# A change to a kernel

A Trainium2 kernel in raw Bass. Each change is traced through the code before it is run; then its result is given, and at the end why.

## The inputs

From the reference program:

~~~python
kernel_name = 'mk_gnn_resnorm_d2_gnn_r64_693cf9'
~~~

The reference program's inputs, by name, type and shape:

~~~text
x: float32 [100000, 64]
src: int32 [50000]
dst: int32 [50000]
edge_type_64: int32 [50000]
edge_weight1: float32 [50000, 1]
L0_gnn_W1l: float32 [64, 64]
L0_gnn_b1l: float32 [64]
L0_gnn_W1r: float32 [64, 64]
L0_gnn_g1: float32 [64]
L0_gnn_beta1: float32 [64]
L0_gnn_W2l: float32 [64, 64]
L0_gnn_b2l: float32 [64]
L0_gnn_W2r: float32 [64, 64]
L0_gnn_g2: float32 [64]
L0_gnn_beta2: float32 [64]
L1_gnn_basis: float32 [64, 64, 64]
L1_gnn_comp: float32 [64, 64]
L1_gnn_bias: float32 [64]
L1_gnn_res_w: float32 [64, 64]
L1_gnn_res_b: float32 [64]
L1_gnn_gamma: float32 [64]
L1_gnn_beta: float32 [64]
~~~

## The kernel

This version passes the check below. Parts that the changes do not touch are left out, as marked.

~~~python
import concourse.bass as bass
from concourse import mybir
from contextlib import ExitStack
N = 100000
E = 50000
D = 64
R = 64
B = 64
EPS = 1e-5
P = 128
TILES = -(-E // (8 * P)) * 8
LAST_TILE = E // P
LAST_ROWS = E - LAST_TILE * P
BLOCKS = 4
TB = TILES // BLOCKS
SUPERS = TILES // 8
HALF = P // 2
RTILES = -(-(E // HALF + R) // 16) * 8
HB = -(-2 * RTILES // P)
RSUPERS = RTILES // 8
RTB = RTILES // BLOCKS
J = 16
CH = P * J
# ... lines 24 to 29 stand in the diff
assert TROWS >= DUMP + 2 * P
fp32 = mybir.dt.float32
bf16 = mybir.dt.bfloat16
i32 = mybir.dt.int32
ALU = mybir.AluOpType
ACT = mybir.ActivationFunctionType
AX = mybir.AxisListType
ds = bass.ds
VECS = ["b1", "g1", "be1", "b2", "g2", "be2", "bias", "res_b", "gamma", "beta"]
class Scope:
    def __init__(self, nc, tag):
        self.nc, self.tag, self.stack, self.sems = nc, tag, ExitStack(), []
    def sb(self, name, shape, dt=fp32):
        return self.stack.enter_context(self.nc.sbuf_tensor(f"{self.tag}_{name}", shape, dt))
    def ps(self, name, shape, dt=fp32):
        return self.stack.enter_context(self.nc.psum_tensor(f"{self.tag}_{name}", shape, dt))
    def sem(self, name):
        self.sems.append(self.nc.alloc_semaphore(f"{self.tag}_{name}"))
        return self.sems[-1]
    def block(self):
        return self.stack.enter_context(self.nc.Block())
    def __enter__(self):
        return self
    def __exit__(self, *error):
        self.stack.close()
        if self.sems:
            self.nc.clear_and_free_semaphores(self.sems)
            self.nc.all_engine_barrier()
        return False
def tile_rows(tensor, first, count, partitions=P, each=J):
    return tensor[ds(first, count), :].rearrange("(p j) d -> p (j d)", j=each)
def bc(ap, shape, axis):
    return ap.unsqueeze(axis).to_broadcast(shape)
class Chain:
    def __init__(self, eng, sem):
        self.eng, self.sem, self.n = eng, sem, 0
    def __call__(self, ins):
        self.n += 1
        ins.then_inc(self.sem, 1)
        self.eng.wait_ge(self.sem, self.n)
class Persistent:
    def __init__(self, s):
        self.ident = s.sb("ident", [P, P])
        self.onesf = s.sb("onesf", [P, P])
        self.onesb = s.sb("onesb", [P, P], bf16)
        self.before = s.sb("before", [P, 2, 2 * P])
# ... lines 76 to 84 left out
        self.wst1 = s.sb("wst1", [P, D])
        self.wst2 = s.sb("wst2", [P, D])
        self.wblk = s.sb("wblk", [P, 4, P])
        self.gcols = s.sb("gcols", [P, 4])
# ... lines 89 to 95 stand in the diff
        self.dcol2 = s.sb("dcol2", [P, RTILES])
        self.ddump2 = s.sb("ddump2", [P, RTILES])
        self.wcol2 = s.sb("wcol2", [P, RTILES])
        self.wrow = s.sb("wrow", [1, RTILES], i32)
    def vec(self, name):
        return self.vecs[:, VECS.index(name), :]
# ... lines 102 to 106 left out
def setup_phase(nc, g, sort, io, dr, t1_filled):
    s = Scope(nc, "su")
    with s:
# ... lines 110 to 116 left out
        wrel = s.sb("wrel", [R, D * D])
# ... lines 118 to 131 left out
        htype = s.sb("htype", [P, HB])
# ... lines 133 to 150 left out
        stored = s.sem("stored")
# ... lines 152 to 157 left out
        def _(sp):
            sp.wait_ge(rows_padded, 4)
            full = 3 * TB * P
# ... lines 161 to 214 left out
        def _(pe):
# ... lines 216 to 238 left out
            for b in range(SUPERS):
                last = nc.tensor.matmul(ps_count[:, :, :], g.onesb[:, :], sort.onehot[:, 8 * b:8 * b + 8, :],
# ... lines 241 to 253 left out
        def _(dve):
            step = Chain(dve, dve_steps)
# ... lines 256 to 270 left out
            nc.vector.tensor_scalar(cent[:, :], g.ident[0:D, 0:D], -1.0 / D, None, ALU.add).then_inc(centering_made, 1)
            for h in range(2):
                half = slice(h * D, (h + 1) * D)
# ... lines 274 to 284 left out
            for q in range(4):
                t = slice(q * TB, (q + 1) * TB)
                nc.vector.tensor_tensor(sort.onehot[:, t, :], bc(g.iota_rel[:, :], [P, TB, R], 1),
                                        bc(tcol[:, t], [P, TB, R], 2), ALU.is_equal).then_inc(onehot_made, 1)
# ... lines 289 to 300 left out
            nc.vector.tensor_copy(g.biases[:, :, :], bc(g.vec("bias"), [P, J, D], 1))
# ... lines 302 to 304 left out
            step(nc.vector.tensor_scalar(halves_i[:, :], count_i[:, :], 6, None, ALU.arith_shift_right))
            step(nc.vector.tensor_scalar(halves_f[:, :], halves_i[:, :], 1.0, None, ALU.max))
            step(nc.vector.tensor_tensor_scan(hend[:, :], g.onesf[:, 0:R], halves_f[:, :], 0.0, ALU.mult, ALU.add))
            step(nc.vector.tensor_tensor(sort.base[:, :], hend[:, :], halves_f[:, :], ALU.subtract))
            step(nc.vector.tensor_scalar(sort.base[:, :], sort.base[:, :], float(HALF), None, ALU.mult))
            step(nc.vector.tensor_tensor(cmp[:, :, :], bc(g.iota_half[:, :], [P, HB, R], 2),
                                         bc(hend[:, :], [P, HB, R], 1), ALU.is_ge))
            step(nc.vector.tensor_reduce(htype[:, :], cmp[:, :, :], AX.X, ALU.add))
# ... lines 313 to 320 stand in the diff
        XD = 0 if relation else D
        xg = s.sb("xg", [P, 4, 2, D + 2 * XD])
        xb = s.sb("xb", [P, 2, 2, P]) if relation else None
        gidx = s.sb("gidx", [P, 4, 2], i32)
# ... lines 325 to 335 left out
        lf = s.sb("lf", [P, J * D])
# ... lines 337 to 348 left out
        ps_t = s.ps("ps_t", [P, 512])
# ... lines 350 to 367 left out
        turned = s.sem("turned")
# ... lines 369 to 371 left out
        lin_stored = s.sem("lin_stored")
        filled = s.sem("filled")
        ranked, rank_used, summed, masked = s.sem("ranked"), s.sem("rank_used"), s.sem("summed"), s.sem("masked")
        placed, last_steps = s.sem("placed"), s.sem("last_steps")
        xr_loaded, xc_summed, xc_meaned = s.sem("xr_loaded"), s.sem("xc_summed"), s.sem("xc_meaned")
        xc_scaled, xc_ready, xc_stored = s.sem("xc_scaled"), s.sem("xc_ready"), s.sem("xc_stored")
# ... lines 378 to 384 stand in the diff
                if b - a == 1:
                    body(a, a)
                else:
                    with eng.Fori(a, b) as c:
                        body(c, a)
        def parts(at):
            return 0 if not 0 <= at < CHUNKS else PLAST if at == CHUNKS - 1 else P
# ... lines 392 to 394 left out
        def _(sp):
# ... lines 396 to 400 left out
            def load_weights(grp, q, old):
# ... lines 402 to 406 left out
                for i in range(2):
                    sp.dma_start(wslot[:, q, i, :], wrel[ds(rows[i], 2 * D), :]).then_inc(w_loaded[q], 16)
# ... lines 409 to 412 left out
            def body(c, at):
                for q in range(4):
# ... lines 415 to 418 left out
                    if q == 1 and fill is not None and parts(at):
                        sp.dma_start(tile_rows(fill[0], c * CH, CH), fill[1]).then_inc(filled, 16)
            over_supers(sp, body)
            if fill is not None:
                sp.wait_ge(filled, 16 * CHUNKS)
        @block.gpsimd
        def _(pool):
            def gather(c, q, used):
# ... lines 427 to 432 left out
                pool.sem_inc(pool_tick, 1)
# ... lines 434 to 439 left out
            if table_filled is not None:
                pool.wait_ge(table_filled, 16 * CHUNKS)
# ... lines 442 to 461 left out
        def _(dve):
# ... lines 463 to 468 left out
            def select(c, q, used):
# ... lines 470 to 480 left out
                for i in range(2):
                    col = ds(2 * grp + i, 1)
                    last = nc.vector.scalar_tensor_tensor(dup[:, q, i, :], drow[:, q, :], dcol[:, col],
                                                          g.before[:, i, :], ALU.is_equal, ALU.mult)
                last.then_inc(select_ready, 1)
            def place(c, h):
# ... lines 487 to 490 left out
                nc.vector.tensor_tensor(work[:, :, :], ps_r[:, 0:4, :], bc(sort.base[:, :], [P, 4, R], 1),
                                        ALU.add).then_inc(summed, 1)
                dve.wait_ge(summed, b + 1)
                nc.vector.tensor_tensor(sort.base[:, :], sort.base[:, :], ps_r[:, 4, :],
                                        ALU.add).then_inc(rank_used, 1)
                nc.vector.tensor_tensor(work[:, :, :], work[:, :, :], sort.onehot[:, ds(4 * b, 4), :],
                                        ALU.mult).then_inc(masked, 1)
                dve.wait_ge(masked, b + 1)
                nc.vector.tensor_reduce(sort.pos[:, ds(4 * b, 4)], work[:, :, :], AX.X, ALU.add).then_inc(placed, 1)
            def add_other(c, at):
# ... lines 501 to 505 left out
                nc.vector.tensor_tensor(xs[0:n, :], xr[0:n, :], xf[0:n, :, :].rearrange("p a b -> p (a b)"),
                                        ALU.add).then_inc(xc_summed, 1)
            def means(c, at):
                n = parts(at)
                dve.wait_ge(xc_summed, c + 1)
                nc.vector.tensor_reduce(xmean[0:n, :], xs[0:n, :].rearrange("p (j d) -> p j d", d=D), AX.X,
                                        ALU.add).then_inc(xc_meaned, 1)
                dve.wait_ge(xc_meaned, c + 1)
                nc.vector.tensor_scalar(xmean[0:n, :], xmean[0:n, :], 1.0 / D, None, ALU.mult).then_inc(xc_scaled, 1)
            def subtract_means(c, at):
# ... lines 516 to 518 left out
                nc.vector.tensor_tensor(x3, x3, bc(xmean[0:n, :], [n, J, D], 2), ALU.subtract).then_inc(xc_ready, 1)
# ... lines 520 to 522 left out
            def body(c, at):
                for q in range(4):
# ... lines 525 to 535 left out
                    nc.vector.scalar_tensor_tensor(first[:, q, :], ps_d[:, :], 1.0,
                                                   ddump[:, cols], ALU.min, ALU.mult).then_inc(dups_read, 1)
# ... lines 538 to 540 left out
                    nc.vector.tensor_tensor(sidx[:, q, :], first[:, q, :], dcol[:, cols],
                                            ALU.add).then_inc(sidx_ready, 1)
                    if sort and q in (1, 3):
                        place(c, q // 2)
                    if x0 is not None and q == 0 and parts(at - 1):
                        subtract_means(c - 1, at - 1)
                    if x0 is not None and q == 2 and parts(at):
                        add_other(c, at)
                    if x0 is not None and q == 3 and parts(at):
                        means(c, at)
# ... lines 551 to 560 stand in the diff
            if x0 is not None:
                subtract_means(CHUNKS - 1, CHUNKS - 1)
            if sort:
                dve.wait_ge(placed, 2 * SUPERS)
                step = Chain(dve, last_steps)
                step(nc.vector.tensor_copy(pos_i[:, :], sort.pos[:, :]))
                step(nc.vector.tensor_scalar(tile_i[:, :], pos_i[:, :], 7, None, ALU.arith_shift_right))
# ... lines 568 to 571 left out
        def _(pe):
            def rank(c, h):
# ... lines 574 to 581 left out
                for k in range(4):
                    last = nc.tensor.matmul(ps_r[:, 4, :], g.onesb[:, :], sort.onehot[:, ds(4 * b + k, 1), :],
                                            start=(k == 0), stop=(k == 3))
                last.then_inc(ranked, 1)
            def body(c, at):
                for q in range(4):
# ... lines 588 to 594 left out
                    for j in range(2):
                        for i in range(2):
                            last = nc.tensor.matmul(ps_d[:, j:j + 1],
                                                    dup[:, q, i, j * P:(j + 1) * P], g.onesb[:, 0:1],
                                                    start=(i == 0), stop=(i == 1))
                    last.then_inc(dups_counted, 1)
# ... lines 601 to 614 left out
                    for i in range(2):
                        last = nc.tensor.matmul(ps_z[a][:, i if relation else 0, :],
# ... lines 617 to 619 left out
                    last.then_inc(z_ready, 1)
                    n = parts(at)
                    if n and q < 2:
# ... lines 623 to 626 left out
                        for k in range(4):
                            last = nc.tensor.transpose(ps_t[:, k * n:(k + 1) * n], xf[0:n, 4 * q + k, :],
                                                       g.ident[0:n, 0:n])
                        last.then_inc(turned, 1)
                    if n and q >= 2:
# ... lines 632 to 635 left out
                        for k in range(4):
                            last = nc.tensor.matmul(ps_l[0:n, k * P:(k + 1) * P], xt[:, h, k * n:(k + 1) * n],
                                                    wblk, start=True, stop=True)
                        last.then_inc(lin_ready, 1)
# ... lines 640 to 642 left out
                    for j in range(2):
                        for i in range(Z):
                            last = nc.tensor.matmul(ps_o[a][:, j * width:j * width + D],
# ... lines 646 to 648 left out
                    last.then_inc(out_ready, 1)
            over_supers(pe, body)
        @block.scalar
        def _(act):
            def spread_rows(c, q, old):
# ... lines 654 to 658 left out
                for h in range(2):
                    rows = slice(h * HALF, (h + 1) * HALF)
                    last = nc.scalar.copy(xb[rows, a, :, h * D:(h + 1) * D], xg[rows, q, :, :])
                last.then_inc(spread, 1)
# ... lines 663 to 665 left out
            def load_other(c, at):
                act.dma_start(xr[0:parts(at), :], chunk(x0, c, at)).then_inc(xr_loaded, 16)
            def store_sums(c, at):
                act.dma_start(chunk(xc_out, c, at), xs[0:parts(at), :]).then_inc(xc_stored, 16)
# ... lines 670 to 674 left out
            def body(c, at):
                for q in range(4):
# ... lines 677 to 684 left out
                    nc.scalar.copy(zs[:, a, :, :], ps_z[a][:, :, :]).then_inc(z_copied, 1)
                    n = parts(at)
                    if n and q < 2:
                        act.wait_ge(turned, 2 * c + q + 1)
                        if at > 0:
                            act.wait_ge(lin_ready, 2 * c + q - 1)
                        nc.scalar.copy(xt[:, q, 0:4 * n], ps_t[:, 0:4 * n]).then_inc(turned_copied, 1)
                    act.wait_ge(out_ready, grp + 1)
                    if at > 0:
# ... lines 694 to 700 stand in the diff
                        act.wait_ge(xc_ready, c)
                        store_sums(c - 1, at - 1)
                    if q == 2 and parts(at + 1):
                        if x0 is not None:
                            act.wait_ge(xc_summed, c + 1)
                        act.wait_ge(turned, 2 * c + 2)
                        load_rows(c + 1, at + 1)
                    if q == 3 and x0 is not None and parts(at + 1):
                        act.wait_ge(xc_summed, c + 1)
                        load_other(c + 1, at + 1)
            over_supers(act, body)
# ... lines 712 to 739 stand in the diff
    def __init__(self, nc, g, s, table, first_tile):
        self.nc, self.g, self.table, self.first_tile = nc, g, table, first_tile
        self.idx = s.sb("rec_idx", [P, DEEP, 4], i32)
        self.val = s.sb("rec_val", [P, DEEP, 4, 4])
# ... lines 744 to 749 left out
    def stage(self, eng):
        def run(c, j, n, age):
            if age >= DEEP:
                eng.wait_ge(self.landed[j], self.done(c, j))
            cols = ds(4 * c + self.first_tile, 4)
            self.nc.vector.tensor_copy(self.idx[:, j, :], self.g.posidx[:, cols])
            self.nc.vector.tensor_copy(self.val[:, j, :, :], self.g.rec[:, cols, :]).then_inc(self.staged, 1)
        return run
    def done(self, c, j):
        return 64 * ((c - j) // DEEP) if isinstance(c, int) else 16 * (c - j)
    def scatter(self, pool):
        def run(c, j, n, age):
            pool.wait_ge(self.staged, c + 1)
            pool.sem_inc(self.tick, 1)
# ... lines 764 to 775 left out
def norm_phase1(nc, g, table, lin, h_out, recs):
    s = Scope(nc, "n1")
    with s:
        W = J * (D + 1)
        tin = s.sb("tin", [P, DEEP, W])
        rin = s.sb("rin", [P, DEEP, J * D])
        a = s.sb("a", [P, DEEP, J * D])
        sq = s.sb("sq", [P, 2, J * D])
# ... lines 784 to 787 left out
        ps_t = [s.ps(f"ps_t{k}", [P, J // 2, P]) for k in range(2)]
# ... lines 789 to 791 left out
        stored = [s.sem(f"stored{j}") for j in range(DEEP)]
        d1, inverted, divided, summed = s.sem("deg_max"), s.sem("inverted"), s.sem("divided"), s.sem("summed")
        squared, reduced, rooted = s.sem("squared"), s.sem("reduced"), s.sem("rooted")
        rsigma, scaled = s.sem("rsigma"), s.sem("scaled")
        turned, clipped, back, h_ready = s.sem("turned"), s.sem("clipped"), s.sem("back"), s.sem("h_ready")
        block = s.block()
        @block.sync
        def _(sp):
            def load(c, j, n, age):
                if age >= DEEP:
                    sp.wait_ge(summed, c - DEEP + 1)
                sp.dma_start(tin[0:n, j, :], tile_rows(table, c * CH, n * J)).then_inc(loaded[j], 16)
                sp.dma_start(rin[0:n, j, :], tile_rows(lin, c * CH, n * J)).then_inc(loaded[j], 16)
            def store(c, j, n, age):
                sp.wait_ge(h_ready, c + 1)
                sp.dma_start(tile_rows(h_out, c * CH, n * J), out[0:n, j, :]).then_inc(stored[j], 16)
# ... lines 808 to 828 left out
            def variance(c, j, n, age):
                dve.wait_ge(squared, c + 1)
                nc.vector.tensor_reduce(var[0:n, j, :], wide(sq[:, j % 2, :], n), AX.X, ALU.add).then_inc(reduced, 1)
            def invert_root(c, j, n, age):
                dve.wait_ge(rooted, c + 1)
                nc.vector.reciprocal(var[0:n, j, :], var[0:n, j, :]).then_inc(rsigma, 1)
            def scale(c, j, n, age):
                dve.wait_ge(rsigma, c + 1)
                a3 = wide(a[:, j, :], n)
                nc.vector.tensor_tensor(a3, a3, bc(var[0:n, j, :], [n, J, D], 2), ALU.mult).then_inc(scaled, 1)
# ... lines 839 to 860 left out
            def square(c, j, n, age):
                act.wait_ge(summed, c + 1)
                if age >= 2:
                    act.wait_ge(reduced, c - 1)
                nc.scalar.activation(sq[0:n, j % 2, :], a[0:n, j, :], ACT.Square).then_inc(squared, 1)
# ... lines 866 to 869 left out
            def clip(c, j, n, age):
                act.wait_ge(turned, c + 1)
                if age >= 2:
                    act.wait_ge(back, c - 1)
                nc.scalar.activation(ht[:, j % 2, :, 0:n], ps_t[j % 2][:, :, 0:n], ACT.Relu, bias=g.gcols[:, 1:2],
                                     scale=g.gcols[:, 0:1]).then_inc(clipped, 1)
# ... lines 876 to 886 left out
def full(c, j, each):
    return each * ((c - j) // DEEP + 1) if isinstance(c, int) else each // DEEP * (c - j) + each
def norm_phase2(nc, g, table, lin, xc, x1_out, recs):
    s = Scope(nc, "n2")
    with s:
        W = J * D
        tin = s.sb("tin", [P, DEEP, W])
        rin = s.sb("rin", [P, DEEP, W])
        xin = s.sb("xin", [P, DEEP, W])
        a = s.sb("a", [P, DEEP, W])
        sq = s.sb("sq", [P, 2, W])
# ... lines 898 to 902 left out
        ps_t = [s.ps(f"ps_t{k}", [P, J // 2, P]) for k in range(2)]
# ... lines 904 to 906 left out
        x_loaded = [s.sem(f"x_loaded{j}") for j in range(DEEP)]
        stored = [s.sem(f"stored{j}") for j in range(DEEP)]
        divided, summed, squared, reduced = s.sem("divided"), s.sem("summed"), s.sem("squared"), s.sem("reduced")
        rooted, rsigma, scaled = s.sem("rooted"), s.sem("rsigma"), s.sem("scaled")
        turned, clipped, back, joined = s.sem("turned"), s.sem("clipped"), s.sem("back"), s.sem("joined")
# ... lines 912 to 916 left out
            def load(c, j, n, age):
                if age >= DEEP:
                    sp.wait_ge(summed, c - DEEP + 1)
                sp.dma_start(tin[0:n, j, :], tile_rows(table, c * CH, n * J)).then_inc(loaded[j], 16)
                sp.dma_start(rin[0:n, j, :], tile_rows(lin, c * CH, n * J)).then_inc(loaded[j], 16)
# ... lines 922 to 925 left out
            def store(c, j, n, age):
                sp.wait_ge(out_ready, c + 1)
                sp.dma_start(tile_rows(x1_out, c * CH, n * J), out[0:n, j, :]).then_inc(stored[j], 16)
# ... lines 929 to 946 left out
            def variance(c, j, n, age):
                dve.wait_ge(squared, c + 1)
                nc.vector.tensor_reduce(var[0:n, j, :], wide(sq[:, j % 2, :], n), AX.X, ALU.add).then_inc(reduced, 1)
            def invert_root(c, j, n, age):
                dve.wait_ge(rooted, c + 1)
                nc.vector.reciprocal(var[0:n, j, :], var[0:n, j, :]).then_inc(rsigma, 1)
            def scale(c, j, n, age):
                dve.wait_ge(rsigma, c + 1)
                a3 = wide(a[:, j, :], n)
                nc.vector.tensor_tensor(a3, a3, bc(var[0:n, j, :], [n, J, D], 2), ALU.mult).then_inc(scaled, 1)
            def join(c, j, n, age):
                dve.wait_ge(back, c + 1)
                dve.wait_ge(x_loaded[j], full(c, j, 16))
                if age >= DEEP:
                    dve.wait_ge(stored[j], full(c, j, 16) - 16)
                nc.vector.tensor_tensor(out[0:n, j, :].rearrange("p (k b) -> p k b", b=P), ps_h[j % 2][0:n, :, :],
                                        xin[0:n, j, :].rearrange("p (k b) -> p k b", b=P),
                                        ALU.add).then_inc(joined, 1)
# ... lines 965 to 978 left out
        def _(pe):
            def turn(c, j, n, age):
# ... lines 981 to 983 left out
                for k in range(J // 2):
                    last = nc.tensor.transpose(ps_t[j % 2][:, k, 0:n], a[0:n, j, k * P:(k + 1) * P],
                                               g.ident[0:n, 0:n])
                last.then_inc(turned, 1)
            def turn_back(c, j, n, age):
# ... lines 989 to 991 left out
                for k in range(J // 2):
                    last = nc.tensor.matmul(ps_h[j % 2][0:n, k, :], ht[:, j % 2, k, 0:n], g.wblk[:, 3, :],
# ... lines 994 to 997 left out
        def _(act):
            def square(c, j, n, age):
                act.wait_ge(summed, c + 1)
                if age >= 2:
                    act.wait_ge(reduced, c - 1)
                nc.scalar.activation(sq[0:n, j % 2, :], a[0:n, j, :], ACT.Square).then_inc(squared, 1)
            def root(c, j, n, age):
                act.wait_ge(reduced, c + 1)
                nc.scalar.activation(var[0:n, j, :], var[0:n, j, :], ACT.Sqrt, bias=g.eps[0:n, :],
                                     scale=1.0 / D).then_inc(rooted, 1)
            def clip(c, j, n, age):
                act.wait_ge(turned, c + 1)
                if age >= 2:
                    act.wait_ge(back, c - 1)
                nc.scalar.activation(ht[:, j % 2, :, 0:n], ps_t[j % 2][:, :, 0:n], ACT.Relu, bias=g.gcols[:, 3:4],
                                     scale=g.gcols[:, 2:3]).then_inc(clipped, 1)
            def square2(c, j, n, age):
                act.wait_ge(joined, c + 1)
                if age >= 2:
                    act.wait_ge(reduced2, c - 1)
                nc.scalar.activation(sq2[0:n, j % 2, :], out[0:n, j, :], ACT.Square).then_inc(squared2, 1)
            def root2(c, j, n, age):
                act.wait_ge(reduced2, c + 1)
                nc.scalar.activation(var2[0:n, j, :], var2[0:n, j, :], ACT.Sqrt, bias=g.eps[0:n, :],
                                     scale=1.0 / D).then_inc(rooted2, 1)
            over_chunks(act, [(root2, 5), (root, 2), (clip, 3), (square, 1), (square2, 4)])
def reload_phase(nc, g, recs, dst2, type_rows):
    s = Scope(nc, "re")
    with s:
        rec = s.sb("rec", [P, RTILES, 4])
        htype = s.sb("htype", [1, RTILES, 2], i32)
        rows = s.sb("rows", [RTB, BLOCKS, P])
        ps_rows = s.ps("ps_rows", [RTB, BLOCKS, P])
        types_loaded = s.sem("types_loaded")
        loaded, turned, copied, stored = s.sem("loaded"), s.sem("turned"), s.sem("copied"), s.sem("stored")
        steps = s.sem("steps")
        block = s.block()
        @block.sync
        def _(sp):
            sp.dma_start(rec[:, :, :].rearrange("p t f -> p (t f)"),
                         recs.rearrange("(p t) f -> p (t f)", p=P)).then_inc(loaded, 16)
            sp.dma_start(htype[:, :, :].rearrange("p t h -> p (t h)"),
                         type_rows[0:2 * RTILES].unsqueeze(0)).then_inc(types_loaded, 16)
            sp.wait_ge(copied, 1)
            sp.dma_start(dst2.rearrange("(b r p) -> r b p", b=BLOCKS, p=P), rows[:, :, :]).then_inc(stored, 16)
            sp.wait_ge(stored, 16)
        @block.vector
        def _(dve):
            dve.wait_ge(loaded, 16)
            nc.vector.tensor_copy(g.dcol2[:, :], rec[:, :, 1]).then_inc(steps, 1)
            nc.vector.tensor_copy(g.srcidx2[:, :], rec[:, :, 0])
            nc.vector.tensor_copy(g.wcol2[:, :], rec[:, :, 2])
            dve.wait_ge(types_loaded, 16)
            nc.vector.tensor_copy(g.wrow[:, :], htype[:, :, 0]).then_inc(steps, 1)
            dve.wait_ge(steps, 2)
            nc.vector.tensor_tensor(g.wrow[:, :], g.wrow[:, :], htype[:, :, 1], ALU.add)
            dve.wait_ge(steps, 1)
            nc.vector.tensor_tensor(g.ddump2[:, :].rearrange("p (g j) -> p g j", j=2),
                                    bc(g.dumpcol[:, :], [P, RTILES // 2, 2], 1),
                                    g.dcol2[:, :].rearrange("p (g j) -> p g j", j=2), ALU.subtract)
        @block.tensor
        def _(pe):
            pe.wait_ge(steps, 1)
            for b in range(BLOCKS):
                last = nc.tensor.transpose(ps_rows[:, b, :], g.dcol2[:, b * RTB:(b + 1) * RTB], g.ident[:, :])
            last.then_inc(turned, 1)
        @block.scalar
# ... lines 1065 to 1071 stand in the diff
        tin = s.sb("tin", [P, DEEP, W])
        rin = s.sb("rin", [P, DEEP, W])
        y = s.sb("y", [P, DEEP, W])
        sq = s.sb("sq", [P, DEEP, W])
        acc = s.sb("acc", [P, W])
        acc2 = s.sb("acc2", [P, W])
        both = s.sb("both", [P, 2, D])
# ... lines 1079 to 1144 stand in the diff
            nc.vector.tensor_reduce(both[:, 0, :], acc[:, :].rearrange("p (j d) -> p d j", d=D), AX.X, ALU.add)
            nc.vector.tensor_reduce(both[:, 1, :], acc2[:, :].rearrange("p (j d) -> p d j", d=D), AX.X,
                                    ALU.add).then_inc(folded, 1)
            dve.wait_ge(totalled, 1)
            step(nc.vector.tensor_scalar(mean[:, :], ps_sum[:, 0, :], 1.0 / N, None, ALU.mult))
            step(nc.vector.tensor_tensor(m2[:, :], mean[:, :], mean[:, :], ALU.mult))
            nc.vector.scalar_tensor_tensor(var[:, :], ps_sum[:, 1, :], 1.0 / N, m2[:, :], ALU.mult,
                                           ALU.subtract).then_inc(var_ready, 1)
            dve.wait_ge(rooted, 1)
# ... lines 1154 to 1165 stand in the diff
        xin = s.sb("xin", [P, DEEP, W])
        a = s.sb("a", [P, DEEP, W])
        at = s.sb("at", [P, 2, J // 2, P])
        sq = s.sb("sq", [P, 2, W])
        out = s.sb("out", [P, DEEP, W])
        var = s.sb("var", [P, DEEP, J])
        ps_t = [s.ps(f"ps_t{k}", [P, J // 2, P]) for k in range(2)]
        ps_c = [s.ps(f"ps_c{k}", [P, J // 2, P]) for k in range(2)]
        y_loaded = [s.sem(f"y_loaded{j}") for j in range(DEEP)]
# ... lines 1175 to 1226 stand in the diff
                pe.wait_ge(joined, c + 1)
                if age >= 2:
                    pe.wait_ge(copied, c - 1)
                for k in range(J // 2):
                    last = nc.tensor.transpose(ps_t[j % 2][:, k, 0:n], a[0:n, j, k * P:(k + 1) * P],
                                               g.ident[0:n, 0:n])
                last.then_inc(turned, 1)
            def centre(c, j, n, age):
                pe.wait_ge(copied, c + 1)
                if age >= 2:
                    pe.wait_ge(out_ready, c - 1)
                for k in range(J // 2):
# ... lines 1239 to 1252 stand in the diff
                    act.wait_ge(reduced, c - 1)
                nc.scalar.activation(sq[0:n, j % 2, :].rearrange("p (k b) -> p k b", b=P), ps_c[j % 2][0:n, :, :],
                                     ACT.Square).then_inc(squared, 1)
            def root(c, j, n, age):
# ... lines 1257 to 1263 stand in the diff
    dr = {"t1": table("sums1", [TROWS, D + 1]), "t2": table("sums2", [TROWS, D]), "t3": table("sums3", [TROWS, D]),
          "lin1": table("lin1", [N, D]), "lin2": table("lin2", [N, D]), "lin3": table("lin3", [N, D]),
          "h1": table("h1", [N, D]), "xc": table("xc", [N, D]), "x1": table("x1", [N, D]), "y": table("y", [N, D]),
          "recs": table("recs", [P * RTILES, 4]), "dst1": table("dst1", [TILES * P]),
          "dst2": table("dst2", [RTILES * P]), "wrel": table("wrel", [2 * R * D, D]),
          "htype": table("htype", [HB * P], i32)}
    top = Scope(nc, "g")
    with top:
# ... lines 1272 to 1274 left out
        with mid:
            sort = Sort(mid)
            setup_phase(nc, g, sort, io, dr, t1_filled)
            edge_phase(nc, g, "e1", io["x"], dr["dst1"], g.srcidx, g.dcol, g.ddump, dr["t1"], D + 1, g.wst1,
                       dr["lin1"], g.wblk[:, 0, :], g.vec("b1"), SUPERS, sort=sort, table_filled=t1_filled,
                       fill=(dr["t2"], g.zero[:, 0:J * D]))
        norm_phase1(nc, g, dr["t1"], dr["lin1"], dr["h1"], dr["recs"])
        edge_phase(nc, g, "e2", dr["h1"], dr["dst1"], g.srcidx, g.dcol, g.ddump, dr["t2"], D, g.wst2,
# ... lines 1283 to 1293 stand in the diff
def kernel(**inputs):
    import numpy as _np
    import concourse.bacc as _bacc
    from concourse import mybir as _mybir
# ... lines 1298 to 1308 left out
~~~

## The check

Each version is built for the chip and then run in the instruction-level simulator with its race detector on. The run must end, and the outputs must be finite and agree with the reference within bounds. A version can fail by a data race, a semaphore race, a deadlock, NaN or inf, wrong values, a read of memory that it has not written, or a refusal by the build. The simulator fills memory that was never written with NaN and refuses most reads of bytes that still belong to an earlier tile. The race detector takes semaphore waits and drains, with what follows from them, as order. Queue order serves between TensorE's matmuls and transposes, except in the row-tile case below; on another engine it does not order a compute instruction's write after an earlier compute instruction's read, whatever the distance. It also counts as data races, when nothing orders them, two engines on one PSUM bank and 32-partition quadrant, reads included; two matmuls from different row tiles of one tiling mode into one bank and quadrant; and two Pool instructions in which different Q7 cores both read or both write the same 16 partitions, the cores being counted from each operand's start partition. A wait on an engine's compute instruction covers its earlier compute instructions. Most reads of SBUF or PSUM bytes last written under another tensor's name are refused, padding included.

## Change 1, to the kernel above

~~~diff
--- before.py
+++ after.py
@@ -24,6 +24,8 @@
 CHUNKS = -(-N // CH)
 PLAST = (N - (CHUNKS - 1) * CH) // J
 assert PLAST * J == N - (CHUNKS - 1) * CH and CHUNKS == SUPERS and TILES % 8 == 0
+KEEP = 20
+assert KEEP % 4 == 0
 TRASH = N
 DUMP = N + 1
 TROWS = CHUNKS * CH
@@ -89,7 +91,8 @@
         self.vecs = s.sb("vecs", [P, len(VECS), D])
         self.eps = s.sb("eps", [P, 1])
         self.inv = s.sb("inv", [P, CHUNKS * J])
-        self.bnab = s.sb("bnab", [P, 2, D])
+        self.bnab = s.sb("bnab", [P, 1, D])
+        self.shiftcol = s.sb("shiftcol", [P, 1])
         self.zero = s.sb("zero", [P, J * (D + 1)])
         self.biases = s.sb("biases", [P, J, D])
         self.srcidx2 = s.sb("srcidx2", [P, RTILES], i32)
@@ -313,8 +316,10 @@
             nc.vector.tensor_scalar(htype_i[:, :], htype[:, :], float(R - 1), float(D), ALU.min,
                                     ALU.mult).then_inc(types_made, 1)
 def edge_phase(nc, g, tag, x, dst_rows, srcidx, dcol, ddump, table, width, wst, lin_out, wblk, lin_bias, supers,
-               wcol=None, wrel=None, sort=None, table_filled=None, fill=None, x0=None, xc_out=None):
+               wcol=None, wrel=None, sort=None, table_filled=None, fill=None, x0=None, xc_out=None,
+               keep=None):
     s = Scope(nc, tag)
+    kept_chunks = 0 if keep is None else KEEP
     relation = wrel is not None
     degree = width > D
     with s:
@@ -378,7 +383,7 @@
         block = s.block()
         last_super = supers - 1
         def over_supers(eng, body):
-            cuts = sorted({0, 1, CHUNKS - 2, CHUNKS - 1, CHUNKS, CHUNKS + 1, last_super, supers})
+            cuts = sorted({0, 1, *([kept_chunks, kept_chunks + 1] if keep is not None else []), CHUNKS - 2, CHUNKS - 1, CHUNKS, CHUNKS + 1, last_super, supers})
             for a, b in zip(cuts, cuts[1:]):
                 if b > supers:
                     break
@@ -551,10 +556,12 @@
                     if parts(at) and q >= 2:
                         h, n = q - 2, parts(at)
                         dve.wait_ge(lin_ready, 2 * c + h + 1)
-                        if at > 0:
-                            dve.wait_ge(lin_stored, 16 * c)
+                        if at > kept_chunks:
+                            dve.wait_ge(lin_stored, 16 * (c - kept_chunks))
+                        half = slice(h * 512, (h + 1) * 512)
                         nc.vector.tensor_tensor(
-                            lf[0:n, h * 512:(h + 1) * 512].rearrange("p (j d) -> p j d", d=D),
+                            (lf[0:n, half] if at >= kept_chunks else keep[:, ds(c, 1), half].rearrange(
+                                "p c x -> p (c x)")).rearrange("p (j d) -> p j d", d=D),
                             ps_l[0:n, :].rearrange("p (j d) -> p j d", d=D),
                             bc(lin_bias[0:n, :], [n, 8, D], 1), ALU.add).then_inc(lin_done, 1)
             over_supers(dve, body)
@@ -694,7 +701,7 @@
                         act.wait_ge(scattered, 32 * (grp - 3))
                     nc.scalar.copy(outs[:, q, :, :].rearrange("p j w -> p (j w)"),
                                    ps_o[a][:, 0:2 * width]).then_inc(out_copied, 1)
-                    if q == 0 and parts(at - 1):
+                    if q == 0 and parts(at - 1) and at > kept_chunks:
                         act.wait_ge(lin_done, 2 * c)
                         act.dma_start(chunk(lin_out, c - 1, at - 1), lf[0:parts(at - 1), :]).then_inc(lin_stored, 16)
                     if q == 1 and x0 is not None and parts(at - 1):
@@ -712,28 +719,39 @@
             if parts(last_super):
                 act.wait_ge(lin_done, 2 * CHUNKS)
                 act.dma_start(chunk(lin_out, CHUNKS - 1, CHUNKS - 1), lf[0:PLAST, :]).then_inc(lin_stored, 16)
-            act.wait_ge(lin_stored, 16 * CHUNKS)
+            act.wait_ge(lin_stored, 16 * (CHUNKS - kept_chunks))
             if x0 is not None:
                 act.wait_ge(xc_ready, CHUNKS)
                 store_sums(CHUNKS - 1, CHUNKS - 1)
                 act.wait_ge(xc_stored, 16 * CHUNKS)
 DEEP = 4
 PEEL = 3 * DEEP
-def over_chunks(eng, stages):
+def over_chunks(eng, stages, keep=0):
     deepest = max(lag for _, lag in stages)
-    def step(s, j, fixed):
+    def step(s, j, fixed, kept):
         for stage, lag in stages:
             if fixed and not 0 <= s - lag < CHUNKS:
                 continue
             n = PLAST if fixed and s - lag == CHUNKS - 1 else P
-            stage(s - lag, (j - lag) % DEEP, n, s - lag if fixed else PEEL)
-    for t in range(PEEL):
-        step(t, t % DEEP, True)
-    with eng.Fori(PEEL // DEEP, (CHUNKS - 1) // DEEP) as k:
-        for j in range(DEEP):
-            step(DEEP * k + j, j, False)
-    for t in range(CHUNKS - 1, CHUNKS + deepest):
-        step(t, t % DEEP, True)
+            age = s - lag if fixed else PEEL
+            if keep and fixed:
+                kept = s - lag < keep
+            stage(s - lag, (j - lag) % DEEP, n, age, *([kept] if keep else []))
+    def peeled(a, b):
+        for t in range(a, b):
+            step(t, t % DEEP, True, False)
+    def looped(a, b, kept):
+        with eng.Fori(a // DEEP, b // DEEP) as k:
+            for j in range(DEEP):
+                step(DEEP * k + j, j, False, kept)
+    peeled(0, PEEL)
+    if keep:
+        looped(PEEL, keep, True)
+        peeled(keep, keep + PEEL)
+        looped(keep + PEEL, CHUNKS - 1, False)
+    else:
+        looped(PEEL, CHUNKS - 1, False)
+    peeled(CHUNKS - 1, CHUNKS + deepest)
 def wide(ap, n, row=D):
     return ap[0:n, :].rearrange("p (j d) -> p j d", d=row)
 class RecordScatter:
@@ -1065,7 +1083,9 @@
         def _(act):
             act.wait_ge(turned, 1)
             nc.scalar.copy(rows[:, :, :], ps_rows[:, :, :]).then_inc(copied, 1)
-def stats_phase(nc, g, table, lin, y_out):
+def keep_chunk(keep, c):
+    return keep[:, ds(c, 1), :].rearrange("p c x -> p (c x)")
+def stats_phase(nc, g, table, lin, y_out, keep):
     s = Scope(nc, "st")
     with s:
         W = J * D
@@ -1079,66 +1099,79 @@
         mean = s.sb("mean", [P, D])
         var = s.sb("var", [P, D])
         m2 = s.sb("m2", [P, D])
+        shift2 = s.sb("shift2", [P, 2, D])
         ps_sum = s.ps("ps_sum", [P, 2, D])
+        ps_shift = s.ps("ps_shift", [P, P])
         t_loaded = [s.sem(f"t_loaded{j}") for j in range(DEEP)]
         r_loaded = [s.sem(f"r_loaded{j}") for j in range(DEEP)]
         stored = [s.sem(f"stored{j}") for j in range(DEEP)]
         cleared, clipped, y_ready, squared = s.sem("cleared"), s.sem("clipped"), s.sem("y_ready"), s.sem("squared")
         acc_added, acc2_added = s.sem("acc_added"), s.sem("acc2_added")
         folded, totalled, rooted, steps = s.sem("folded"), s.sem("totalled"), s.sem("rooted"), s.sem("steps")
-        var_ready = s.sem("var_ready")
+        act_tick = s.sem("act_tick")
+        var_ready, shift_ready, shift_turned = s.sem("var_ready"), s.sem("shift_ready"), s.sem("shift_turned")
         block = s.block()
         @block.sync
         def _(sp):
-            def load(c, j, n, age):
+            def load(c, j, n, age, kept):
                 if age >= DEEP:
                     sp.wait_ge(y_ready, c - DEEP + 1)
                 sp.dma_start(tin[0:n, j, :], tile_rows(table, c * CH, n * J)).then_inc(t_loaded[j], 16)
-                sp.dma_start(rin[0:n, j, :], tile_rows(lin, c * CH, n * J)).then_inc(r_loaded[j], 16)
-            def store(c, j, n, age):
+                if not kept:
+                    sp.dma_start(rin[0:n, j, :], tile_rows(lin, c * CH, n * J)).then_inc(r_loaded[j], 16)
+            def store(c, j, n, age, kept):
+                if kept:
+                    return
                 sp.wait_ge(y_ready, c + 1)
                 sp.dma_start(tile_rows(y_out, c * CH, n * J), y[0:n, j, :]).then_inc(stored[j], 16)
-            over_chunks(sp, [(load, 0), (store, 2)])
+            over_chunks(sp, [(load, 0), (store, 2)], KEEP)
             for j in range(DEEP):
-                sp.wait_ge(stored[j], 16 * len(range(j, CHUNKS, DEEP)))
+                sp.wait_ge(stored[j], 16 * len(range(KEEP + j, CHUNKS, DEEP)))
         @block.scalar
         def _(act):
-            def clip(c, j, n, age):
-                act.wait_ge(r_loaded[j], full(c, j, 16))
-                nc.scalar.activation(rin[0:n, j, :], rin[0:n, j, :], ACT.Relu).then_inc(clipped, 1)
-            def square(c, j, n, age):
+            def clip(c, j, n, age, kept):
+                if not kept:
+                    act.wait_ge(r_loaded[j], full(c - KEEP, j, 16))
+                lin_rows = keep_chunk(keep, c) if kept else rin[0:n, j, :]
+                nc.scalar.activation(lin_rows, lin_rows, ACT.Relu).then_inc(clipped, 1)
+            def square(c, j, n, age, kept):
                 act.wait_ge(y_ready, c + 1)
                 if age >= DEEP:
                     act.wait_ge(acc2_added, c - DEEP + 1)
-                nc.scalar.activation(sq[0:n, j, :], y[0:n, j, :], ACT.Square).then_inc(squared, 1)
-            over_chunks(act, [(clip, 0), (square, 1)])
+                y_rows = keep_chunk(keep, c) if kept else y[0:n, j, :]
+                if kept:
+                    act.sem_inc(act_tick, 1)
+                nc.scalar.activation(sq[0:n, j, :], y_rows, ACT.Square).then_inc(squared, 1)
+            over_chunks(act, [(clip, 0), (square, 1)], KEEP)
             act.wait_ge(var_ready, 1)
             nc.scalar.activation(var[:, :], var[:, :], ACT.Sqrt, bias=g.eps[:, :], scale=1.0).then_inc(rooted, 1)
         @block.gpsimd
         def _(pool):
-            nc.gpsimd.memset(acc[:, :], 0.0).then_inc(acc_added, 1)
-            def add(c, j, n, age):
-                pool.wait_ge(y_ready, c + 1)
-                pool.wait_ge(acc_added, c + 1)
-                nc.gpsimd.tensor_tensor(acc[0:n, :], acc[0:n, :], y[0:n, j, :], ALU.add).then_inc(acc_added, 1)
-            over_chunks(pool, [(add, 1)])
+            nc.gpsimd.memset(acc2[:, :], 0.0).then_inc(acc2_added, 1)
+            def add_squares(c, j, n, age):
+                pool.wait_ge(squared, c + 1)
+                pool.wait_ge(acc2_added, c + 1)
+                nc.gpsimd.tensor_tensor(acc2[0:n, :], acc2[0:n, :], sq[0:n, j, :], ALU.add).then_inc(acc2_added, 1)
+            over_chunks(pool, [(add_squares, 1)])
         @block.vector
         def _(dve):
-            nc.vector.memset(acc2[:, :], 0.0).then_inc(acc2_added, 1)
-            def make_y(c, j, n, age):
+            nc.vector.memset(acc[:, :], 0.0).then_inc(acc_added, 1)
+            def make_y(c, j, n, age, kept):
                 dve.wait_ge(t_loaded[j], full(c, j, 16))
                 dve.wait_ge(clipped, c + 1)
-                if age >= DEEP:
-                    dve.wait_ge(stored[j], full(c, j, 16) - 16)
+                if not kept and not (isinstance(c, int) and c < KEEP + DEEP):
+                    dve.wait_ge(stored[j], full(c - KEEP, j, 16) - 16)
                     dve.wait_ge(acc_added, c - DEEP + 2)
                     dve.wait_ge(squared, c - DEEP + 1)
-                nc.vector.scalar_tensor_tensor(y[0:n, j, :], tin[0:n, j, :], 0.0, rin[0:n, j, :], ALU.max,
+                lin_rows, y_rows = [keep_chunk(keep, c)] * 2 if kept else [rin[0:n, j, :], y[0:n, j, :]]
+                nc.vector.scalar_tensor_tensor(y_rows, tin[0:n, j, :], 0.0, lin_rows, ALU.max,
                                                ALU.add).then_inc(y_ready, 1)
-            def add_squares(c, j, n, age):
-                dve.wait_ge(squared, c + 1)
-                dve.wait_ge(acc2_added, c + 1)
-                nc.vector.tensor_tensor(acc2[0:n, :], acc2[0:n, :], sq[0:n, j, :], ALU.add).then_inc(acc2_added, 1)
-            over_chunks(dve, [(make_y, 0), (add_squares, 2)])
+            def add(c, j, n, age, kept):
+                dve.wait_ge(y_ready, c + 1)
+                dve.wait_ge(acc_added, c + 1)
+                y_rows = keep_chunk(keep, c) if kept else y[0:n, j, :]
+                nc.vector.tensor_tensor(acc[0:n, :], acc[0:n, :], y_rows, ALU.add).then_inc(acc_added, 1)
+            over_chunks(dve, [(make_y, 0), (add, 1)], KEEP)
             step = Chain(dve, steps)
             dve.wait_ge(acc_added, CHUNKS + 1)
             dve.wait_ge(acc2_added, CHUNKS + 1)
@@ -1154,12 +1187,19 @@
             step(nc.vector.reciprocal(m2[:, :], var[:, :]))
             step(nc.vector.tensor_tensor(g.bnab[:, 0, :], g.vec("gamma"), m2[:, :], ALU.mult))
             step(nc.vector.tensor_tensor(mean[:, :], mean[:, :], g.bnab[:, 0, :], ALU.mult))
-            nc.vector.tensor_tensor(g.bnab[:, 1, :], g.vec("beta"), mean[:, :], ALU.subtract)
+            for h in range(2):
+                last = nc.vector.tensor_tensor(shift2[:, h, :], g.vec("beta"), mean[:, :], ALU.subtract)
+            last.then_inc(shift_ready, 1)
+            dve.wait_ge(shift_turned, 1)
+            nc.vector.tensor_copy(g.shiftcol[:, :], ps_shift[:, 0:1])
         @block.tensor
         def _(pe):
             pe.wait_ge(folded, 1)
             nc.tensor.matmul(ps_sum[:, :, :], g.onesf[:, :], both[:, :, :], start=True, stop=True).then_inc(totalled, 1)
-def final_phase(nc, g, x1, y, out_dram):
+            pe.wait_ge(shift_ready, 1)
+            nc.tensor.transpose(ps_shift[:, :], shift2[:, :, :].rearrange("p h d -> p (h d)"),
+                                g.ident[:, :]).then_inc(shift_turned, 1)
+def final_phase(nc, g, x1, y, out_dram, keep):
     s = Scope(nc, "fi")
     with s:
         W = J * D
@@ -1175,52 +1215,54 @@
         x_loaded = [s.sem(f"x_loaded{j}") for j in range(DEEP)]
         stored = [s.sem(f"stored{j}") for j in range(DEEP)]
         gained, joined, turned, copied = s.sem("gained"), s.sem("joined"), s.sem("turned"), s.sem("copied")
-        shifted = s.sem("shifted")
         centred, squared, reduced = s.sem("centred"), s.sem("squared"), s.sem("reduced")
         rooted, rsigma, out_ready = s.sem("rooted"), s.sem("rsigma"), s.sem("out_ready")
         block = s.block()
         @block.sync
         def _(sp):
-            def load(c, j, n, age):
+            def load(c, j, n, age, kept):
                 if age >= DEEP:
                     sp.wait_ge(turned, c - DEEP + 1)
-                sp.dma_start(a[0:n, j, :], tile_rows(y, c * CH, n * J)).then_inc(y_loaded[j], 16)
+                if not kept:
+                    sp.dma_start(a[0:n, j, :], tile_rows(y, c * CH, n * J)).then_inc(y_loaded[j], 16)
                 sp.dma_start(xin[0:n, j, :], tile_rows(x1, c * CH, n * J)).then_inc(x_loaded[j], 16)
-            def store(c, j, n, age):
+            def store(c, j, n, age, kept):
                 sp.wait_ge(out_ready, c + 1)
                 sp.dma_start(tile_rows(out_dram, c * CH, n * J), out[0:n, j, :]).then_inc(stored[j], 16)
-            over_chunks(sp, [(load, 0), (store, 5)])
+            over_chunks(sp, [(load, 0), (store, 6)], KEEP)
             for j in range(DEEP):
                 sp.wait_ge(stored[j], 16 * len(range(j, CHUNKS, DEEP)))
         @block.gpsimd
         def _(pool):
-            def gain(c, j, n, age):
-                pool.wait_ge(y_loaded[j], full(c, j, 16))
-                a3 = wide(a[:, j, :], n)
-                nc.gpsimd.tensor_tensor(a3, a3, bc(g.bnab[0:n, 0, :], [n, J, D], 1), ALU.mult).then_inc(gained, 1)
+            def join(c, j, n, age):
+                pool.wait_ge(x_loaded[j], full(c, j, 16))
                 pool.wait_ge(gained, c + 1)
-                nc.gpsimd.tensor_tensor(a3, a3, bc(g.bnab[0:n, 1, :], [n, J, D], 1), ALU.add).then_inc(shifted, 1)
-            over_chunks(pool, [(gain, 0)])
+                nc.gpsimd.tensor_tensor(a[0:n, j, :], a[0:n, j, :], xin[0:n, j, :], ALU.add).then_inc(joined, 1)
+            over_chunks(pool, [(join, 1)])
         @block.vector
         def _(dve):
-            def join(c, j, n, age):
-                dve.wait_ge(x_loaded[j], full(c, j, 16))
-                dve.wait_ge(shifted, c + 1)
-                nc.vector.tensor_tensor(a[0:n, j, :], a[0:n, j, :], xin[0:n, j, :], ALU.add).then_inc(joined, 1)
-            def variance(c, j, n, age):
+            def gain(c, j, n, age, kept):
+                if kept and age >= DEEP:
+                    dve.wait_ge(turned, c - DEEP + 1)
+                if not kept:
+                    dve.wait_ge(y_loaded[j], full(c - KEEP, j, 16))
+                y_rows = keep_chunk(keep, c).rearrange("p (j d) -> p j d", d=D) if kept else wide(a[:, j, :], n)
+                nc.vector.tensor_tensor(wide(a[:, j, :], n), y_rows, bc(g.bnab[0:n, 0, :], [n, J, D], 1),
+                                        ALU.mult).then_inc(gained, 1)
+            def variance(c, j, n, age, kept):
                 dve.wait_ge(squared, c + 1)
                 nc.vector.tensor_reduce(var[0:n, j, :], wide(sq[:, j % 2, :], n), AX.X, ALU.add).then_inc(reduced, 1)
-            def invert_root(c, j, n, age):
+            def invert_root(c, j, n, age, kept):
                 dve.wait_ge(rooted, c + 1)
                 nc.vector.reciprocal(var[0:n, j, :], var[0:n, j, :]).then_inc(rsigma, 1)
-            def scale(c, j, n, age):
+            def scale(c, j, n, age, kept):
                 dve.wait_ge(rsigma, c + 1)
                 if age >= DEEP:
                     dve.wait_ge(stored[j], full(c, j, 16) - 16)
                 nc.vector.tensor_tensor(wide(out[:, j, :], n),
                                         ps_c[j % 2][0:n, :, :].rearrange("p k (i d) -> p (k i) d", d=D),
                                         bc(var[0:n, j, :], [n, J, D], 2), ALU.mult).then_inc(out_ready, 1)
-            over_chunks(dve, [(variance, 3), (join, 1), (invert_root, 3), (scale, 3)])
+            over_chunks(dve, [(variance, 4), (gain, 0), (invert_root, 4), (scale, 4)], KEEP)
         @block.tensor
         def _(pe):
             def turn(c, j, n, age):
@@ -1239,14 +1281,15 @@
                     last = nc.tensor.matmul(ps_c[j % 2][0:n, k, :], at[:, j % 2, k, 0:n], g.wblk[:, 3, :],
                                             start=True, stop=True)
                 last.then_inc(centred, 1)
-            over_chunks(pe, [(centre, 2), (turn, 1)])
+            over_chunks(pe, [(centre, 3), (turn, 2)])
         @block.scalar
         def _(act):
-            def copy_turned(c, j, n, age):
+            def shift_turned(c, j, n, age):
                 act.wait_ge(turned, c + 1)
                 if age >= 2:
                     act.wait_ge(centred, c - 1)
-                nc.scalar.copy(at[:, j % 2, :, 0:n], ps_t[j % 2][:, :, 0:n]).then_inc(copied, 1)
+                nc.scalar.activation(at[:, j % 2, :, 0:n], ps_t[j % 2][:, :, 0:n], ACT.Identity,
+                                     bias=g.shiftcol[:, :]).then_inc(copied, 1)
             def square(c, j, n, age):
                 act.wait_ge(centred, c + 1)
                 if age >= 2:
@@ -1257,7 +1300,7 @@
                 act.wait_ge(reduced, c + 1)
                 nc.scalar.activation(var[0:n, j, :], var[0:n, j, :], ACT.Sqrt, bias=g.eps[0:n, :],
                                      scale=1.0 / D).then_inc(rooted, 1)
-            over_chunks(act, [(root, 3), (square, 2), (copy_turned, 1)])
+            over_chunks(act, [(root, 4), (square, 3), (shift_turned, 2)])
 def gnn_kernel(nc, io, out):
     def table(name, shape, dt=fp32):
         return nc.dram_tensor(name, shape, dt).ap()
@@ -1283,11 +1326,15 @@
                    dr["lin2"], g.wblk[:, 1, :], g.vec("b2"), SUPERS,
                    fill=(dr["t3"], g.biases[:, :, :].rearrange("p j d -> p (j d)")), x0=io["x"], xc_out=dr["xc"])
         norm_phase2(nc, g, dr["t2"], dr["lin2"], dr["xc"], dr["x1"], dr["recs"])
-        reload_phase(nc, g, dr["recs"], dr["dst2"], dr["htype"])
-        edge_phase(nc, g, "e3", dr["x1"], dr["dst2"], g.srcidx2, g.dcol2, g.ddump2, dr["t3"], D, None,
-                   dr["lin3"], g.wblk[:, 2, :], g.vec("res_b"), RSUPERS, wcol=g.wcol2, wrel=dr["wrel"])
-        stats_phase(nc, g, dr["t3"], dr["lin3"], dr["y"])
-        final_phase(nc, g, dr["x1"], dr["y"], out)
+        late = Scope(nc, "late")
+        with late:
+            keep = late.sb("keep", [P, KEEP, J * D])
+            reload_phase(nc, g, dr["recs"], dr["dst2"], dr["htype"])
+            edge_phase(nc, g, "e3", dr["x1"], dr["dst2"], g.srcidx2, g.dcol2, g.ddump2, dr["t3"], D, None,
+                       dr["lin3"], g.wblk[:, 2, :], g.vec("res_b"), RSUPERS, wcol=g.wcol2, wrel=dr["wrel"],
+                       keep=keep)
+            stats_phase(nc, g, dr["t3"], dr["lin3"], dr["y"], keep)
+            final_phase(nc, g, dr["x1"], dr["y"], out, keep)
 _INS = ["x", "src", "dst", "edge_type_64", "edge_weight1", "L0_gnn_W1l", "L0_gnn_b1l", "L0_gnn_W1r", "L0_gnn_g1",
         "L0_gnn_beta1", "L0_gnn_W2l", "L0_gnn_b2l", "L0_gnn_W2r", "L0_gnn_g2", "L0_gnn_beta2", "L1_gnn_basis",
         "L1_gnn_comp", "L1_gnn_bias", "L1_gnn_res_w", "L1_gnn_res_b", "L1_gnn_gamma", "L1_gnn_beta"]
~~~

### Trace

**Step 1, the hunks in order.**
- Constants: `KEEP = 20`, with a multiple-of-4 assert.
- Persistent: `bnab` shrinks to one row, and `shiftcol` [P,1] is new.
- `edge_phase`: `keep` and `kept_chunks` are new, two cuts are added, the destination of the linear result changes, and the `lin_stored` counts and the store guard change.
- `over_chunks`: three ranges when `keep` is set, and a `kept` argument for the stages.
- `stats_phase`: chunks below 20 stay in `keep`. The `acc` sum moves from Pool to Vector, and the `acc2` sum moves from Vector to Pool. `shift2`, `ps_shift`, `act_tick`, `shift_ready` and `shift_turned` are new.
- `final_phase`: gain moves to Vector, join moves to Pool, the shift becomes an activation bias, and the lags grow by one.
- `gnn_kernel`: scope `late` holds `keep` [P, 20, 1024] around reload, e3, stats and final.

**Step 2, constants.** CHUNKS = ceil(100000/2048) = 49, PLAST = 1696/16 = 106, RSUPERS = 53. For e3 the cuts are 0, 1, 20, 21, 47, 48, 49, 50, 52, 53. The loop 1..20 has at=1, so it is all kept. Trip 20 stands alone, and the loop 21..47 has at=21. No loop mixes kept and unkept chunks.

**Step 3, are the `lin_stored` counts in e3 right?** At c=20, Vector writes `lf` with no wait, the first use. At c=21 the scalar queue passes `at > kept_chunks`, waits `lin_done` 42 and stores chunk 20. Vector at c=21 waits for 16*(21-20) = 16. At c=46 it waits for 416, which is 26 stores, chunks 20 to 45. The last store is chunk 48, issued at c=49, for 29 in all, and the final wait is 16*29. With `keep` None the value is 0: at>0 waits for 16*c as before, and `parts(-1)` is 0 anyway. These counts agree. The waits that guard `ps_l` on TensorE are in left-out lines.

**Step 4, space.** `keep` takes 80 KiB per partition. Stats adds four 16 KiB buffers and about 9 KiB more, and final adds about 64 KiB. The printed persistent tensors come to roughly 28 KiB, and some are left out. The stats sum is about 181 KiB plus the left-out ones, against about 208 KiB usable. The total cannot be formed exactly, but nothing printed passes the limit.

**Step 5, who writes `keep` before it is read?** e3 writes chunks 0..19, both halves, under that name. Stats' `clip` reads and rewrites them in a later block. All kept chunks have 128 partitions, so every byte is covered.

**Step 6, `over_chunks` with 20.** It peels 0..11, loops k=3,4 (12..19, kept), peels 20..31 with `kept = s - lag < 20`, loops k=8..11 (32..47), and peels from 48. At 32 the deepest lag in final is 6, giving chunk 26, which is unkept. Slots remain chunk modulo 4, since 20 is a multiple of 4. `full(c - KEEP, j, 16)` for c=24, j=0 gives 32, the second load of slot 0. That matches loads 20 and 24.

**Step 7, `make_y` and `y`.** Chunks 20..23 write fresh slots. c=24 waits `stored[0]` at 32-16 = 16 (store of 20), `acc_added` 22 (memset 1, add(20) brings 22) and `squared` 21 (square(20)). All three readers of the slot are covered. Kept chunks write their own `keep` chunk in place after `clipped` c+1. The final `stored` counts for j=0 are len(20,24,..,48) = 8, correct.

**Step 8, the moved sum of squares: who protects `sq`?** `sq` has four slots. Its writer is scalar: `act.wait_ge(acc2_added, c - DEEP + 1)` when `age >= DEEP`, then the Square into `sq[0:n, j, :]`. Its reader is now Pool: `nc.gpsimd.tensor_tensor(acc2..., sq[0:n, j, :], ALU.add).then_inc(acc2_added, 1)`.

The count is 1 after the memset, and `add_squares(c)` raises it to c+2. For c=4, slot 0, the wait is for 4-4+1 = 1, which the memset alone meets. `add_squares(0)`, the reader of slot 0, only raises it to 2. For a middle trip, c=30, the wait is 27, met by `add_squares(25)`. The reader of the same slot, `add_squares(26)`, gives 28. For the last, c=48, the wait is 45, from `add_squares(43)`, while the reader is 44. The threshold is one short throughout.

**Step 9, why did that hold before, and does another path close it?** Before, `add_squares` ran on Vector at lag 2, so `add_squares(0)` came at step 2, ahead of `make_y(4)` at step 4. `square(4)` waits `y_ready` 5, which is raised by `make_y(4)`, and a wait on an engine's compute instruction covers its earlier compute instructions. That closed the missing count.

Now `y_ready` still comes from Vector, but the reader is on Pool. `make_y(4)` waits for `t_loaded[0]` and `clipped` 5. The load for 4 waits for `y_ready` 1, and `clip(4)` waits for nothing from Pool. DVE's `add` waits only for `y_ready` and `acc_added`, both now Vector's own. The only semaphore Pool raises in this phase is `acc2_added`. `act_tick` is raised by scalar and is not waited on in the printed code. Hence nothing orders Pool's read of `sq` slot 0 in `add_squares(0)` before scalar's write in `square(4)`. The Trainium skill's overview says that engines run in parallel and synchronise only through semaphores.

**Step 10, the `acc` side and the tail.** `add(c)` waits `acc_added` c+1 and `y_ready` c+1, so the chain is complete. The final wait for both sums is CHUNKS+1 = 50. `shift2` is written twice by Vector before `shift_ready`, which covers both. The transpose [128,128] writes 512 bytes per partition of `ps_shift`, and the copy to `shiftcol` follows `shift_turned`.

**Step 11, final.** For kept chunks `gain` waits `turned` c-3, so turn(c-4) has released slot `a`. Unkept chunks have the load wait instead. `join` on Pool waits `gained` and `x_loaded`, uses SBUF operands only, and raises `joined` for `turn`. Reuse of `xin` is covered through `turned`, which follows `joined`. After transposing, row b is feature b modulo 64 in two copies, which matches `shift2`'s two halves, so the bias is the right value. `variance` at lag 4 follows `square` at lag 3, and no cycle appears.

**Step 12, weighing.** Everything printed in e3, the loop splits and final closes. The `sq` slot reuse in stats does not: Pool's read of chunk c-4 and scalar's write of chunk c have no ordering path from c=4 on, on every schedule. Values may still come out right, but the detector works from order. The forecast is a data race on `sq`, first between `add_squares(0)` and `square(4)`.

Verdict before the run: it fails with a data race (chance of passing: 4 in 100).

### Result

The version failed with a data race.

~~~text
RaceCondition: Single-core race (core 0)
WRITE(st_sq) without proper synchronization with prior op READ(st_sq) which is Pool instruction #2871, but this WRITE is only synchronized with Pool instructions through #2870.
Prior Instruction I-11513 :  PL TensorTensor wait:S[st_acc2_added]>=1 out=[dt.float32@st_acc2_set:[[1024, 128], [1, 1024]]] in=[dt.float32@st_acc2_set:[[1024, 128], [1, 1024]], dt.float32@st_sq_set:[[4096, 128], [1, 1024]]] op=AluOpType.add  update:S[st_acc2_added]++1
Current Instruction I-11284 : ACT Activation out=[dt.float32@st_sq_set:[[4096, 128], [1, 1024]]] in=[dt.float32@late_keep_set+4096:[[20480, 128], [1, 1024]], 0, 1, 0] func=ActivationFunctionType.Square  update:S[st_squared]++1
~~~

## Trying a fix

Step 8 found this fault. The WRITE is `square(4)`, its input at `late_keep_set+4096` being chunk 4; the prior READ, Pool #2871 waiting for `acc2_added` 1, is `add_squares(0)`, while #2870 is the memset. The wait has to count one more.

~~~diff
--- before.py
+++ after.py
@@ -1138,5 +1138,5 @@
                 act.wait_ge(y_ready, c + 1)
                 if age >= DEEP:
-                    act.wait_ge(acc2_added, c - DEEP + 1)
+                    act.wait_ge(acc2_added, c - DEEP + 2)
                 y_rows = keep_chunk(keep, c) if kept else y[0:n, j, :]
                 if kept:
~~~

`square(4)` now waits for 2, which `add_squares(0)` raises; `square(48)` waits for 46, raised by `add_squares(44)`. Every reuse of a `sq` slot follows its Pool reader. No cycle appears: `add_squares(c - 4)` needs only `square(c - 4)` and the Pool sum before it. No buffer or semaphore is added. The remaining risk is a second fault in the new `final_phase`, which the first run had not reached. Chance of passing: 90 in 100.

The patched version passed the check.

The run confirms that counting one more orders `square` after the Pool reader of its slot, and that nothing else in the patched version stops the check. It was not run on a chip. The patch cures the fault: each threshold is the count of that reader and no later one. The change's parts passed together, and no run tested one of them alone.

## Why change 1 failed

A wait has to reach the count that the reader of the same slot raises, the memset's increment included, unless another wait already orders that reader. Before the change one did: Vector ran `(make_y, 0), (add_squares, 2)`, so the `y_ready` wait covered the read. That a wait on an engine's compute instruction covers its earlier compute instructions comes from the check; the short count comes from the code.

On a chip the fault is real: the overview page says engines run in parallel and synchronise only through semaphores, so a lagging Pool can sum overwritten squares (not run).

The trace in hindsight. The forecast before the first run was right, with the right cause. Steps 8 and 9 hold and decide the case; the run with only this wait changed bears them out.

Step 1 is false in "the lags grow by one": `join` stays at 1, and `load` and `gain` stay at 0; `store`, `variance`, `invert_root`, `scale`, `centre`, `turn`, `root`, `square` and the copy stage grow. Its "three ranges" fits only the calls under `if keep:`; with the peels before and after them there are five, as step 6 lists.

Step 3 left TensorE's `ps_l` guards, and step 4 the full space total, to left-out lines. The patched version passes, which settles for the check the doubts on `ps_l`, on space and on the final phase.

To carry over. When a buffer's reader moves to another engine, recount the writer's wait on the reader's semaphore, including any increment made before the reader's, such as an initial memset's: a count that falls short may have been covered only by the old engine's order behind another semaphore.
